# A change to a kernel

A Trainium2 kernel in raw Bass. Each change is traced through the code before it is run; then its result is given, and at the end why.

## The inputs

From the reference program:

~~~python
kernel_name = 'mk_dlrm_tower_d1_rec_r8_170c80'
~~~

The reference program's inputs, by name, type and shape:

~~~text
r_dense_t: float32 [512, 256]
ids: int32 [512, 26]
tbl_0: float32 [1250, 64]
tbl_1: float32 [12500, 64]
tbl_2: float32 [125000, 64]
tbl_3: float32 [12500, 64]
tbl_4: float32 [1250, 64]
tbl_5: float32 [1000, 64]
tbl_6: float32 [12500, 64]
tbl_7: float32 [1250, 64]
tbl_8: float32 [12500, 64]
tbl_9: float32 [125000, 64]
tbl_10: float32 [1000, 64]
tbl_11: float32 [1000, 64]
tbl_12: float32 [1250, 64]
tbl_13: float32 [12500, 64]
tbl_14: float32 [12500, 64]
tbl_15: float32 [12500, 64]
tbl_16: float32 [12500, 64]
tbl_17: float32 [1000, 64]
tbl_18: float32 [1000, 64]
tbl_19: float32 [1250, 64]
tbl_20: float32 [1000, 64]
tbl_21: float32 [125000, 64]
tbl_22: float32 [1000, 64]
tbl_23: float32 [1250, 64]
tbl_24: float32 [1000, 64]
tbl_25: float32 [1000, 64]
W_top1: float32 [768, 512]
b_top1: float32 [512]
W_top2: float32 [512, 256]
b_top2: float32 [256]
W_top3: float32 [256, 1]
L0_rec_Wd: float32 [128, 256]
L0_rec_gd: float32 [128]
L0_rec_bd: float32 [128]
L0_rec_Ws: float32 [128, 64]
L0_rec_gs: float32 [128]
L0_rec_bs: float32 [128]
L0_rec_Wsi: float32 [32, 26]
L0_rec_gsi: float32 [32]
L0_rec_bsi: float32 [32]
L0_rec_Wl: float32 [512, 528]
L0_rec_gl: float32 [512]
L0_rec_bl: float32 [512]
~~~

## The kernel

This version passes the check below. Parts that the changes do not touch are left out, as marked.

~~~python
from contextlib import ExitStack
import concourse.bass as bass
from concourse import mybir
F32 = mybir.dt.float32
I32 = mybir.dt.int32
ALU = mybir.AluOpType
ACT = mybir.ActivationFunctionType
AX = mybir.AxisListType.X
P = 128
BATCH, NSP, DSP = 512, 26, 64
E, PROJ = 128, 32
FLIN, FOUT = 512, 384
DENSE, H1, H2 = 256, 512, 256
EPS = 1e-5
BLOCKS, BU, HS, US = 4, 4, 64, 16
UNITS = BLOCKS * BU
BS = 2 * HS
SLOTS = HS * NSP // P
ALL_SLOTS = BLOCKS * SLOTS
NEW = ((0, 4), (4, 7), (7, 10), (10, 13))
SPAN = 6
KD, KZ, K1, K2 = DENSE // P, FOUT // P, H1 // P, H2 // P
COLS = PROJ + 1
CW = 5
FIRST = [1, 5, 9, 15, 20, 25, 30]
ROWS = [PROJ + 1 - i for i in FIRST]
BASE = [0] + [PROJ + 2 + sum(ROWS[1:q]) for q in range(1, 7)]
KL = BASE[6] + ROWS[6]
EXTRA = PROJ
LAST = BLOCKS - 1
LINEAR = BU + 2
PS = BS // 2
FIRST_IDS = 2 * NEW[0][1]
NA = PROJ + 2
GQ = 8
HD_STEPS = (4, 5, 9, 13)
GROUPS = ((0, 1), (1, 1), (2, 1), (LAST, 2), (LAST, 2))
NG = len(GROUPS)
WIDTHS = (KD * E, E, P, SLOTS * PROJ, SLOTS * SPAN, 1, PROJ, CW * PROJ, CW, 1, CW, 1, CW, 1, 2 * KZ)
SMALL = [sum(WIDTHS[:n]) for n in range(len(WIDTHS) + 1)]
LATE_WIDTHS = (P, H2, H2, H2 // 2, H2 // 2)
LATE = [sum(LATE_WIDTHS[:n]) for n in range(len(LATE_WIDTHS) + 1)]
SP_RELAYS, POOL_RELAYS = (0, 2, 4), (1, 3, 5, 6)
def first_sample(c):
    return P * c // NSP
def pieces(j):
    out = []
    for c in range(SLOTS):
        lo = max(US * j, first_sample(c))
        hi = min(US * j + US - 1, (P * c + P - 1) // NSP)
        if lo <= hi:
            out.append((c, lo, hi + 1))
    return out
def tower(nc, table, ids, small, rows, bs_rows, dense, wl, w1, w2, late, out):
    with ExitStack() as ctx:
        def sb(name, shape, dt=F32):
            return ctx.enter_context(nc.sbuf_tensor(name, shape, dt))
        def ps(name):
            return ctx.enter_context(nc.psum_tensor(name, [P, 512], F32))
        def sem(name):
            return ctx.enter_context(nc.semaphore(name))
# ... lines 62 to 90 left out
        B = sb("B", [P, 2, US * PROJ])
# ... lines 92 to 118 left out
        U = sb("U", [P, 2, US * PROJ])
# ... lines 120 to 123 left out
        T = sb("T", [P, 2, 2, US, 2 + PROJ])
# ... lines 125 to 178 left out
        def zs_of(k):
            b, g = GROUPS[k]
            n = 7 * CW * (BS // g)
            at = max(0, k - LAST) * n
            return Zs[:, b % 2, at:at + n].rearrange("p (c s) -> p c s", s=BS // g)
        def zt_of(k):
            b, g = GROUPS[k]
            n = CW * (BS // g)
            at = max(0, k - LAST) * n
            return Zt[:, b, at:at + n].rearrange("p (c s) -> p c s", s=BS // g)
        def z_places(u, gq):
            k = u // BU if u < BU * LAST else LAST + u % BU // 2
            lo = 2 * US * (u % (BU // GROUPS[k][1])) + GQ * gq
            bank = psZ if u < UNITS - 1 else psU
            return (zs_of(k)[:, 0:COLS, lo:lo + GQ].rearrange("p c s -> p s c"),
                    bank[gq * PROJ:(gq + 1) * PROJ, 0:GQ * COLS].rearrange("p (s c) -> p s c", s=GQ))
        def relay(queue, k, q, landed):
            queue.dma_start(zt_of(k)[BASE[q]:BASE[q] + ROWS[q], :, :],
                            zs_of(k)[FIRST[q] - 1:PROJ, CW * q:CW * (q + 1), :]).then_inc(landed, 16)
        block = ctx.enter_context(nc.Block())
        @block.sync
        def _(sp):
# ... lines 201 to 223 left out
            for k in range(NG):
                n = P // GROUPS[k][1]
                at = k * BS if k < LAST else LAST * BS + (k - LAST) * PS
                sp.wait_ge(y_ready, k + 1)
                sp.dma_start(out[at:at + n, :], y_all[0:n, k:k + 1]).then_inc(d_out, 16)
# ... lines 229 to 248 left out
        def _(pe):
            def transposes(u):
                b, (lo, hi) = u // BU, NEW[u % BU]
                pe.wait_ge(sT_ready, u) if u else pe.wait_ge(wsT_ready, 1)
                for n, c in enumerate(range(lo, hi)):
                    pe.wait_ge(gathered[SLOTS * b + c], 32)
                    mm = pe.transpose(psT[:, n * P:(n + 1) * P], g_sb[:, SLOTS * b + c, :], eye_sb)
                mm.then_inc(tr_done, 1)
            def norms(u):
                lo, hi = NEW[u % BU]
                pe.wait_ge(sT_ready, u + 1)
                if u == 0:
                    pe.wait_ge(gram_ready, 2)
                else:
                    pe.wait_ge(A_mul, u)
                for n in range(hi - lo):
                    mm = pe.matmul(psG[:, n * P:(n + 1) * P], sT[:, u % 2, n * P:(n + 1) * P], gram[:, :],
                                   start=True, stop=True)
                mm.then_inc(G_done, 1)
            def mix(u):
                b, j = u // BU, u % BU
                pe.wait_ge(s_scaled, u + 1)
                if u == 0:
                    pe.wait_ge(wsi_ready, 1)
                    pe.wait_ge(bias_kept, 1)
                else:
                    pe.wait_ge(U_ready, u)
                ps_ = pieces(j)
# ... lines 277 to 282 left out
            def project(u):
                last = u == UNITS - 1
                if last:
                    pe.wait_ge(B_added, 2 * u - 1)
                    pe.matmul(psB[0][:, :].rearrange("p (s j) -> p s j", j=PROJ), bs_sb[0:1, 0:E],
                              wsum[:, :].rearrange("p (o j) -> p o j", o=1).broadcast_to([1, US, PROJ]),
                              start=True, stop=False)
                pe.wait_ge(U_ready, u + 1)
                if u == 0:
                    pe.wait_ge(w_prep, 5)
                else:
                    pe.wait_ge(B_added, 2 * u)
                for h in range(2):
                    pe.matmul(psB[h][:, :], ws_g[h * DSP:(h + 1) * DSP, :], U[h * DSP:(h + 1) * DSP, u % 2, :],
                              start=not (last and h == 0), stop=True).then_inc(B_done, 1)
            def inner(u):
                pe.wait_ge(x_in, u + 1)
                if u == 0:
                    pe.wait_ge(xT_ready, 1)
                elif u == UNITS - 1:
                    pe.wait_ge(U_ready, UNITS)
                else:
                    pe.wait_ge(Z_kept, 4 * u)
                bank = psZ if u < UNITS - 1 else psU
                for quarters in ((0, 1, 2, 3),) if u < UNITS - 1 else ((0, 1), (2, 3)):
                    pe.wait_ge(T_ready, 2 * u + 1 + quarters[-1] // 2)
                    for n in range(GQ):
                        for gq in quarters:
                            h, s = gq // 2, (gq % 2) * GQ + n
                            mm = pe.matmul(bank[gq * PROJ:(gq + 1) * PROJ, n * COLS:(n + 1) * COLS],
                                           T[:, u % 2, h, s, 2:2 + PROJ], T[:, u % 2, h, s, 0:COLS],
                                           start=True, stop=True)
                            if n == GQ - 1:
                                mm.then_inc(Z_done, 1)
            def linear(k, lo=0, hi=CW):
                b, g = GROUPS[k]
                s, w = P // g, FLIN // g
                if lo == 0:
                    if k < LAST:
                        pe.wait_ge(d_zt[k], 7 * 16)
                        if k:
                            pe.wait_ge(h2_added, k)
                        else:
                            pe.wait_ge(x1_ready, 1)
                            pe.wait_ge(m_kept, 1)
                    else:
                        pe.wait_ge(d_zt[k], len(SP_RELAYS) * 16)
                        pe.wait_ge(d_zt_pool[k - LAST], len(POOL_RELAYS) * 16)
                        if k == LAST:
                            pe.wait_ge(sT_ready, UNITS)
                        else:
                            pe.wait_ge(T_ready, 2 * UNITS)
                for jj in range(lo, hi):
                    for n in range(g):
                        mm = pe.matmul(psL[k][n * s:(n + 1) * s, 0:w], zt_of(k)[0:KL, jj, :], wl_g[0:KL, jj, n * w:(n + 1) * w],
                                       start=(jj == 0), stop=(jj == CW - 1))
                if hi == CW:
                    mm.then_inc(W_done, 1)
            def turn_z(k):
                g = GROUPS[k][1]
                pe.wait_ge(zc_ready, k + 1)
                if k < LAST:
                    pe.wait_ge(hd_ready, (2, 3, 4)[k])
                elif k == LAST:
                    pe.wait_ge(A_mul, UNITS)
                for c in range(KZ if g == 1 else 2):
                    mm = pe.transpose(psQ[k][:, c * P:(c + 1) * P], zc[:, c * P:(c + 1) * P], eye_sb)
                mm.then_inc(ztr_done, 1)
            def place(c, g):
                n, tiles = divmod(c, K1 // g)
                return slice(tiles * P + n * (P // g), tiles * P + (n + 1) * (P // g))
            def top1(k, lo=0, hi=KZ):
                g = GROUPS[k][1]
                s, w = P // g, H1 // g
                if lo == 0:
                    pe.wait_ge(zT_ready, k + 1)
                    pe.wait_ge(z_squared, min(k, LAST) + 1)
                    if k == 0:
                        pe.wait_ge(w1_ready, KZ)
                    if k == NG - 1:
                        pe.wait_ge(h2_added, LAST)
                for c in range(lo, hi):
                    for n in range(g):
                        mm = pe.matmul(psF[k][n * s:(n + 1) * s, 0:w], zT[:, place(c, g)],
                                       w1_g[:, c, n * w:(n + 1) * w], start=(c == 0), stop=(c == KZ - 1))
                if hi == KZ:
                    mm.then_inc(h1_done, 1)
            def turn_h(k):
                g = GROUPS[k][1]
                pe.wait_ge(h1_ready, k + 1)
                for c in range(K1 // g):
                    mm = pe.transpose(psR[k][:, c * P:(c + 1) * P], h1[:, c * P:(c + 1) * P], eye_sb)
                mm.then_inc(htr_done, 1)
            def layer2(k):
                g = GROUPS[k][1]
                s, w = P // g, H2 // g
                pe.wait_ge(h1T_ready, k + 1)
                if k == 0:
                    pe.wait_ge(d_w2, 16)
                if k == NG - 1:
                    pe.wait_ge(z_squared, NG)
                for c in range(K1):
                    for n in range(g):
                        mm = pe.matmul(psO[k][n * s:(n + 1) * s, 0:w], h1T[:, place(c, g)],
                                       w2_sb[:, c, n * w:(n + 1) * w], start=(c == 0), stop=(c == K1 - 1))
                mm.then_inc(h2_done, 1)
            def fold(k):
                pe.wait_ge(z_squared, k + 1)
                pe.wait_ge(Z_kept, 4 * UNITS)
                pe.wait_ge(d_late, 16)
                pe.matmul(psS[k][:, 0:1], same_sb, ssq[:, k:k + 1], start=True, stop=True).then_inc(folded, 1)
            def fold_y(k):
                pe.wait_ge(y_summed, k + 1)
                pe.wait_ge(sd_ready, k + 1)
                pe.matmul(psS[k][0:PS, 0:1], same_sb[:, 0:PS], y_part[:, k:k + 1], start=True,
                          stop=True).then_inc(y_folded, 1)
            def dense_part(b):
                if b == 0:
                    pe.wait_ge(d_w1d, 16)
                    pe.wait_ge(bz_ready, 1)
                else:
                    pe.wait_ge(hd_ready, b)
                if b >= 2:
                    pe.wait_ge(h1T_ready, b - 1)
                for k, g, at in ((b, 1, 0),) if b < LAST else ((LAST, 2, 0), (LAST + 1, 2, H1 // 2)):
                    s, w = P // g, H1 // g
                    first = b * P + (k - b) * s
                    for c in range(KD + 1):
                        for n in range(g):
                            mm = pe.matmul(psH[n * s:(n + 1) * s, at:at + w],
                                           dense_sb[:, c, first:first + s] if c < KD else one_r[0:1, 0:s],
                                           w1_sb[:, KZ + c, n * w:(n + 1) * w] if c < KD else bz[0:1, n * w:(n + 1) * w],
                                           start=(c == 0), stop=(c == KD))
                mm.then_inc(hd_done, 1)
            def bias_part():
                pe.wait_ge(d_w1, 16)
                pe.wait_ge(x1_ready, 1)
                for k in range(KZ):
                    pe.matmul(psH[0:1, :], bl_c[:, k:k + 1], w1_sb[:, k, :], start=(k == 0), stop=False)
                pe.matmul(psH[0:1, :], one_r[0:1, 0:1], bs_sb[0:1, E:], start=False, stop=True).then_inc(bz_done, 1)
            def shift_part(lo, hi):
                if lo == 0:
                    pe.wait_ge(am_ready, 1)
                    pe.wait_ge(d_wl, 16)
                for jj in range(lo, hi):
                    mm = pe.matmul(psW[0:NA, :], am[0:KL, jj, :], wl_sb[0:KL, jj, :], start=(jj == 0),
                                   stop=(jj == CW - 1))
                if hi == CW:
                    mm.then_inc(m_done, 1)
            def x_part():
                pe.wait_ge(x_col, 1)
                for s in range(4):
                    mm = pe.transpose(psZ[:, s * P:(s + 1) * P], xn[:, s, :], eye_sb)
                mm.then_inc(x_tr, 1)
            def x_sum():
                pe.matmul(psH[EXTRA:EXTRA + 2, :], ones2[:, :], xT[:, :], start=True, stop=True).then_inc(x1_done, 1)
            pe.wait_ge(d_small, 16)
            pe.wait_ge(w_prep, 2)
            pe.transpose(psT[:, 0:P], ws_c[:, :], eye_sb).then_inc(wsT_done, 1)
            pe.wait_ge(wsT_ready, 1)
            pe.matmul(psG[:, 0:P], wsT[:, :], wsT[:, :], start=True, stop=True).then_inc(gram_done, 1)
            pe.wait_ge(w_prep, 4)
            pe.matmul(psU[0:1, 0:PROJ], sel_sb, wsi_c[:, 0, :], start=True, stop=True).then_inc(wsum_done, 1)
            pe.wait_ge(d_dense, 16)
            for s in range(4):
                for k in range(KD):
                    mm = pe.matmul(psH[:, s * E:(s + 1) * E], dense_sb[:, k, s * P:(s + 1) * P],
                                   wd_sb[:, k, :], start=(k == 0), stop=(k == KD - 1))
            mm.then_inc(x_mul, 1)
            pe.wait_ge(d_bs, 16)
            pe.wait_ge(wsum_ready, 1)
            pe.matmul(psU[:, 0:PROJ], bs_sb[:, 0:E], wsum[:, :], start=True, stop=True).then_inc(bias_done, 1)
            transposes(0)
            norms(0)
            def step(t):
                b, j = (t - LINEAR) // BU, (t - LINEAR) % BU
                late_step = 0 <= b < LAST
                mix(t)
                if t == UNITS - 2:
                    linear(b, 0, 2)
                if t + 1 < UNITS:
                    transposes(t + 1)
                if late_step and j == 1 and t < UNITS - 1:
                    turn_z(b)
                if late_step and j == 2:
                    turn_h(b)
                project(t)
                if t + 1 < UNITS:
                    norms(t + 1)
                else:
                    turn_z(b)
                if t:
                    inner(t - 1)
                if t == 0:
                    x_part()
                if t == 1:
                    shift_part(0, 3)
                if t == 2:
                    shift_part(3, CW)
                    x_sum()
                if t == 3:
                    bias_part()
                if t in HD_STEPS:
                    dense_part(HD_STEPS.index(t))
                if late_step and j == 0:
                    linear(b, 2 if t == UNITS - 2 else 0, CW)
                if late_step and j == 1 and t < UNITS - 1:
                    top1(b)
                if late_step and j == 2:
                    layer2(b)
            for t in range(UNITS):
                step(t)
            top1(LAST - 1, 0, 2)
            inner(UNITS - 1)
            top1(LAST - 1, 2, KZ)
            linear(LAST)
            turn_h(LAST - 1)
            turn_z(LAST)
            layer2(LAST - 1)
            fold(LAST)
            top1(LAST)
            linear(LAST + 1)
            turn_h(LAST)
            turn_z(LAST + 1)
            layer2(LAST)
            top1(LAST + 1)
            fold(LAST + 1)
            fold_y(LAST)
            turn_h(LAST + 1)
            layer2(LAST + 1)
            fold_y(LAST + 1)
        @block.scalar
        def _(act):
            def rows_out(u):
                lo, hi = NEW[u % BU]
                act.wait_ge(tr_done, u + 1)
                if u >= 2:
                    act.wait_ge(G_done, u - 1)
                act.activation(sT[:, u % 2, 0:(hi - lo) * P], psT[:, 0:(hi - lo) * P], ACT.Copy).then_inc(sT_ready, 1)
            def deviation_a(u):
                n = 2 * (NEW[u % BU][1] - NEW[u % BU][0])
                act.wait_ge(A_q, u + 1)
                if u:
                    act.wait_ge(A_r, u)
                act.activation(sdA[:, 0:n], qA[:, 0:n], ACT.Sqrt, bias=eps_c[:, :], scale=1.0 / E).then_inc(A_sd, 1)
            def keep_u(u):
                act.wait_ge(U_done, u + 1)
                if u >= 2:
                    act.wait_ge(B_done, 2 * (u - 1))
                act.activation(U[:, u % 2, :], psU[:, :], ACT.Copy).then_inc(U_ready, 1)
            def squares_b(u, h):
                if u == UNITS - 1 and h == 0:
                    act.wait_ge(B_done, 2 * u + 1)
                    at = psB[0][:, :]
                else:
                    act.wait_ge(B_added, min(2 * u + h + 1, 2 * UNITS - 1))
                    at = B[:, h, :]
                if u:
                    act.wait_ge(B_summed, 2 * (u - 1) + h + 1)
                act.activation(sqB[:, h, :], at, ACT.Square).then_inc(B_squared, 1)
            def deviation_b(u, h):
                act.wait_ge(B_summed, 2 * u + h + 1)
                if u:
                    act.wait_ge(B_recip, 2 * (u - 1) + h + 1)
                act.activation(sdB[:, h, :], ssB[:, h, :], ACT.Sqrt, bias=eps_c[:, :],
                               scale=1.0 / PROJ).then_inc(B_sd, 1)
            def enter_x(u):
                if u == 0:
                    act.wait_ge(xT_ready, 1)
                    act.wait_ge(fills, 2)
                if u >= 2:
                    act.wait_ge(Z_done, 4 * (u - 1))
                act.activation(T[:, u % 2, :, :, 1:2],
                               xT[:, 2 * US * u:2 * US * (u + 1)].rearrange("p (h s o) -> p h s o", h=2, o=1),
                               ACT.Copy).then_inc(x_in, 1)
            def keep_z(u, gq):
                b, j = u // BU, u % BU
                act.wait_ge(Z_done, 4 * u + gq + 1)
                if j == 0 and gq == 0:
                    if b == 0:
                        act.wait_ge(fills, 5)
                    if b >= 2:
                        act.wait_ge(d_zt[b - 2], 7 * 16)
                to, product = z_places(u, gq)
                act.activation(to, product, ACT.Copy).then_inc(Z_kept, 1)
            def keep_zc(k):
                n = FOUT if k < LAST else 2 * P
                act.wait_ge(W_done, k + 1)
                if k:
                    act.wait_ge(ztr_done, k)
                act.activation(zc[:, 0:n], psL[k][:, 0:n], ACT.Copy).then_inc(zc_ready, 1)
            def square_z(k):
                n = FLIN // GROUPS[k][1]
                if k:
                    act.wait_ge(z_squared, k)
                act.activation(z_sq[:, 0:n], psL[k][:, 0:n], ACT.Square,
                               accum_out=ssq[:, k:k + 1]).then_inc(z_squared, 1)
            def keep_zT(k):
                n = FOUT if k < LAST else 2 * P
                act.wait_ge(ztr_done, k + 1)
                if k:
                    act.wait_ge(h1_done, k)
                act.activation(zT[:, 0:n], psQ[k][:, 0:n], ACT.Copy).then_inc(zT_ready, 1)
            def deviation_z(k):
                if k < LAST:
                    act.wait_ge(z_squared, k + 1)
                    at = ssq[:, k:k + 1]
                else:
                    act.wait_ge(folded, k - LAST + 1)
                    at = psS[k][:, 0:1]
                act.activation(sd[:, k:k + 1], at, ACT.Sqrt, bias=eps_c[:, :], scale=1.0 / FLIN).then_inc(sd_ready, 1)
            def relu_h(k):
                n = H1 // GROUPS[k][1]
                act.wait_ge(htr_done, k + 1)
                if k:
                    act.wait_ge(h2_done, k)
                act.activation(h1T[:, 0:n], psR[k][:, 0:n], ACT.Relu).then_inc(h1T_ready, 1)
            def keep_hd(b):
                act.wait_ge(hd_done, b + 1)
                act.activation(hd[:, b, :], psH[:, :], ACT.Copy).then_inc(hd_ready, 1)
            def sum_wl(lo, hi):
                if lo == 0:
                    act.wait_ge(d_wl, 16)
                for jj in range(lo, hi):
                    act.activation(wl_g[:, jj, :], wl_sb[:, jj, :], ACT.Identity,
                                   accum_out=wl_sum[:, jj:jj + 1]).then_inc(wl_summed, 1)
            def scale_wl(lo, hi):
                if lo == 0:
                    act.wait_ge(wl_mean, 1)
                    act.wait_ge(wl_summed, CW)
                for jj in range(lo, hi):
                    act.activation(wl_g[:, jj, :], wl_sb[:, jj, :], ACT.Identity, bias=wl_off[:, jj:jj + 1],
                                   scale=gg[:, jj:jj + 1]).then_inc(wl_scaled, 1)
            act.wait_ge(d_ids, 16)
            act.dma_start(dense_sb[:, :, :], dense).then_inc(d_dense, 16)
            act.dma_start(rows_sb[:, :], rows.broadcast_to([P, rows.shape[1]])).then_inc(d_rows, 16)
            act.dma_start(bs_sb[:, :], bs_rows).then_inc(d_bs, 16)
            act.wait_ge(eps_ready, 1)
            act.activation(first_root[:, :], eps_c[:, :], ACT.Sqrt)
            act.wait_ge(wsT_done, 1)
            act.activation(wsT[:, :], psT[:, 0:P], ACT.Copy).then_inc(wsT_ready, 1)
            act.wait_ge(wsum_done, 1)
            act.activation(wsum[:, :], psU[0:1, 0:PROJ], ACT.Copy).then_inc(wsum_ready, 1)
            act.wait_ge(x_stat, 2)
            act.activation(xsd[:, :], xmv[:, :, 1], ACT.Sqrt, bias=eps_c[:, :]).then_inc(x_sd, 1)
            rows_out(0)
            sum_wl(0, 2)
            deviation_a(0)
            sum_wl(2, CW)
            def step(t):
                b, j = (t - LINEAR) // BU, (t - LINEAR) % BU
                late_step = 0 <= b < LAST
                if late_step and j == 1:
                    keep_zc(b)
                    square_z(b)
                keep_u(t)
                if t + 1 < UNITS:
                    rows_out(t + 1)
                if late_step and j == 1 and t < UNITS - 1:
                    keep_zT(b)
                if late_step and j == 2:
                    relu_h(b)
                if t - 1 in HD_STEPS:
                    keep_hd(HD_STEPS.index(t - 1))
                if t == 4:
                    act.wait_ge(bz_done, 1)
                    act.activation(bz[:, :], psH[0:1, :], ACT.Copy).then_inc(bz_ready, 1)
                squares_b(t, 0)
                squares_b(t, 1)
                if t == 0:
                    act.wait_ge(x_tr, 1)
                    act.activation(xT[:, :], psZ[:, :], ACT.Copy).then_inc(xT_ready, 1)
                enter_x(t)
                if t + 1 < UNITS:
                    deviation_a(t + 1)
                if 0 < t < UNITS - 1:
                    keep_z(t - 1, 0)
                deviation_b(t, 0)
                if t == UNITS - 1:
                    keep_zT(b)
                    deviation_b(t, 1)
                    for gq in range(3):
                        keep_z(t - 1, gq)
                elif t:
                    keep_z(t - 1, 1)
                    keep_z(t - 1, 2)
                    deviation_b(t, 1)
                    keep_z(t - 1, 3)
                else:
                    deviation_b(t, 1)
                if late_step and j == 1 and t < UNITS - 1:
                    deviation_z(b)
                if t == 1:
                    scale_wl(0, 2)
                if t == 2:
                    scale_wl(2, 3)
                if t == 3:
                    act.wait_ge(x1_done, 1)
                    act.wait_ge(fills, 5)
                    act.activation(Zt[EXTRA:EXTRA + 2, 0:LAST, 0:BS],
                                   psH[EXTRA:EXTRA + 2, 0:LAST * BS].rearrange("p (b s) -> p b s", b=LAST),
                                   ACT.Identity, bias=one_row[EXTRA:EXTRA + 2, :])
                    act.activation(Zt[EXTRA:EXTRA + 2, LAST, :].rearrange("p (h c s) -> p h c s", h=2, c=CW)[:, :, 0, :],
                                   psH[EXTRA:EXTRA + 2, LAST * BS:].rearrange("p (h s) -> p h s", h=2),
                                   ACT.Identity, bias=one_row[EXTRA:EXTRA + 2, :]).then_inc(x1_ready, 1)
                    scale_wl(3, CW)
                if t == 4:
                    act.wait_ge(m_shift, 1)
                    act.wait_ge(wl_scaled, CW)
                    act.activation(wl_g[0:NA, 0, :], psW[0:NA, :], ACT.Identity, bias=m_off[0:NA, :],
                                   scale=g_i[0:NA, :]).then_inc(m_kept, 1)
            for t in range(UNITS):
                step(t)
            keep_z(UNITS - 1, 0)
            keep_z(UNITS - 1, 1)
            deviation_z(LAST - 1)
            keep_zc(LAST)
            relu_h(LAST - 1)
            square_z(LAST)
            keep_zT(LAST)
            deviation_z(LAST)
            keep_zc(LAST + 1)
            relu_h(LAST)
            keep_zT(LAST + 1)
            square_z(LAST + 1)
            deviation_z(LAST + 1)
            relu_h(LAST + 1)
        @block.vector
        def _(dve):
            def mult_a(u):
                b, (lo, hi) = u // BU, NEW[u % BU]
                n = hi - lo
                dve.wait_ge(G_done, u + 1)
                dve.tensor_tensor(prod[:, 0:n * P], psG[:, 0:n * P],
                                  g_sb[:, SLOTS * b + lo:SLOTS * b + hi, :].rearrange("p k d -> p (k d)"),
                                  ALU.mult).then_inc(A_mul, 1)
            def sums_a(u):
                n = NEW[u % BU][1] - NEW[u % BU][0]
                dve.wait_ge(A_mul, u + 1)
                dve.tensor_reduce(qA[:, 0:2 * n], prod[:, 0:n * P].rearrange("p (m d) -> p m d", d=DSP), AX,
                                  ALU.add).then_inc(A_sum, 1)
                dve.wait_ge(A_sum, u + 1)
                dve.tensor_scalar(qA[:, 0:2 * n], qA[:, 0:2 * n], 0.0, None, ALU.max).then_inc(A_q, 1)
            def recip_a(u):
                n = NEW[u % BU][1] - NEW[u % BU][0]
                dve.wait_ge(A_sd, u + 1)
                dve.reciprocal(rA[:, 0:2 * n], sdA[:, 0:2 * n]).then_inc(A_r, 1)
            def scale_a(u):
                b, (lo, hi) = u // BU, NEW[u % BU]
                n = hi - lo
                dve.wait_ge(A_r, u + 1)
                s = g_sb[:, SLOTS * b + lo:SLOTS * b + hi, :].rearrange("p k (h d) -> p (k h) d", h=2)
                dve.tensor_tensor(s, s, rA[:, 0:2 * n].rearrange("p (m o) -> p m o", o=1).broadcast_to([P, 2 * n, DSP]),
                                  ALU.mult).then_inc(s_scaled, 1)
            def add_b(u, h):
                dve.wait_ge(B_done, 2 * u + h + 1)
                if u:
                    dve.wait_ge(T_ready, 2 * (u - 1) + h + 1)
                dve.tensor_tensor(B[:, h, :].rearrange("p (s j) -> p s j", j=PROJ),
                                  psB[h][:, :].rearrange("p (s j) -> p s j", j=PROJ),
                                  bias[:, :].rearrange("p (o j) -> p o j", o=1).broadcast_to([P, US, PROJ]),
                                  ALU.add).then_inc(B_added, 1)
            def sums_b(u, h):
                dve.wait_ge(B_squared, 2 * u + h + 1)
                dve.tensor_reduce(ssB[:, h, :], sqB[:, h, :].rearrange("p (s j) -> p s j", j=PROJ), AX,
                                  ALU.add).then_inc(B_summed, 1)
            def recip_b(u, h):
                dve.wait_ge(B_sd, 2 * u + h + 1)
                dve.reciprocal(rB[:, h, :], sdB[:, h, :]).then_inc(B_recip, 1)
            def norm_b(u, h):
                dve.wait_ge(B_recip, 2 * u + h + 1)
                if u >= 2:
                    dve.wait_ge(Z_done, 4 * (u - 1))
                at = psB[0][:, :] if u == UNITS - 1 and h == 0 else B[:, h, :]
                dve.tensor_tensor(T[:, u % 2, h, :, 2:], at.rearrange("p (s j) -> p s j", j=PROJ),
                                  rB[:, h, :].rearrange("p (s o) -> p s o", o=1).broadcast_to([P, US, PROJ]),
                                  ALU.mult).then_inc(T_ready, 1)
            def add_h1(k):
                n = H1 // GROUPS[k][1]
                b, at = GROUPS[k][0], max(0, k - LAST) * n
                dve.wait_ge(sd_ready, k + 1)
                dve.wait_ge(h1_done, k + 1)
                if k < LAST:
                    dve.wait_ge(hd_ready, k + 1)
                else:
                    dve.wait_ge(hd_ready, BLOCKS)
                if k:
                    dve.wait_ge(htr_done, k)
                dve.scalar_tensor_tensor(out=h1[:, 0:n], in0=hd[:, b, at:at + n], scalar=sd[:, k:k + 1],
                                         in1=psF[k][:, 0:n], op0=ALU.mult, op1=ALU.add).then_inc(h1_ready, 1)
                dve.reciprocal(zr[:, k:k + 1], sd[:, k:k + 1]).then_inc(r_ready, 1)
            def add_h2(k):
                n = H2 // GROUPS[k][1]
                b2, w3 = (b2_1, w3_1) if k < LAST else (b2_2, w3_2)
                if k == 0:
                    dve.wait_ge(d_late, 16)
                dve.wait_ge(h2_done, k + 1)
                if k:
                    dve.wait_ge(y_summed, k)
                dve.scalar_tensor_tensor(out=h2[:, 0:n], in0=b2, scalar=sd[:, k:k + 1], in1=psO[k][:, 0:n],
                                         op0=ALU.mult, op1=ALU.add).then_inc(h2_added, 1)
                dve.wait_ge(h2_added, k + 1)
                dve.scalar_tensor_tensor(out=h2w[:, 0:n], in0=h2[:, 0:n], scalar=0.0, in1=w3, op0=ALU.max, op1=ALU.mult,
                                         accum_out=y_part[:, k:k + 1]).then_inc(y_summed, 1)
            def finish_y(k):
                n = P // GROUPS[k][1]
                dve.wait_ge(r_ready, k + 1)
                dve.wait_ge(y_summed, k + 1)
                at = y_part[:, k:k + 1]
                if k >= LAST:
                    dve.wait_ge(y_folded, k - LAST + 1)
                    at = psS[k][0:n, 0:1]
                dve.tensor_tensor(y_all[0:n, k:k + 1], at, zr[0:n, k:k + 1], ALU.mult).then_inc(y_ready, 1)
            dve.memset(eps_c[:, :], EPS).then_inc(eps_ready, 1)
            dve.memset(ones2[:, 0:1], 1.0).then_inc(fills, 1)
            dve.memset(T[:, :, :, :, 0:1], 1.0).then_inc(fills, 1)
            dve.memset(Zs[:, :, COLS * BS:], 0.0).then_inc(fills, 1)
            dve.memset(ones2[:, 1:2], 0.0)
            dve.memset(gram[:, :], 0.0)
            dve.memset(one_r[:, :], 1.0).then_inc(fills, 1)
            dve.memset(Zt[EXTRA:EXTRA + 32, :, :], 0.0).then_inc(fills, 1)
            dve.wait_ge(d_more, 16)
            dve.tensor_tensor(row_id[:, FIRST_IDS:], more_ids[:, 0, :], more_ids[:, 1, :],
                              ALU.add).then_inc(more_added, 1)
            dve.wait_ge(d_small, 16)
            dve.tensor_reduce(ws_mean[:, :], ws_sb, AX, ALU.add).then_inc(w_prep, 1)
            dve.wait_ge(w_prep, 1)
            dve.scalar_tensor_tensor(out=ws_c[:, :], in0=ws_mean[:, :].broadcast_to([P, E]), scalar=-1.0 / E,
                                     in1=ws_sb, op0=ALU.mult, op1=ALU.add).then_inc(w_prep, 1)
            wsi = wsi_f.rearrange("p (c j) -> p c j", c=SLOTS)
            dve.tensor_reduce(wsi_sum[:, :], wsi, AX, ALU.add).then_inc(w_prep, 1)
            dve.wait_ge(w_prep, 3)
            dve.scalar_tensor_tensor(
                out=wsi_c[:, :, :], scalar=-1.0 / PROJ, in1=wsi, op0=ALU.mult, op1=ALU.add,
                in0=wsi_sum[:, :].rearrange("p (c o) -> p c o", o=1).broadcast_to([P, SLOTS, PROJ]),
            ).then_inc(w_prep, 1)
            mask = mask_f.rearrange("p (c w) -> p c w", c=SLOTS)
            def spread(c):
                return dve.tensor_tensor(
                    wsi_x[:, c, :, :], wsi_c[:, c:c + 1, :].broadcast_to([P, SPAN, PROJ]),
                    mask[:, c, :].rearrange("p (w o) -> p w o", o=1).broadcast_to([P, SPAN, PROJ]), ALU.mult)
            dve.wait_ge(w_prep, 4)
            for c in range(4):
                spread(c)
            dve.wait_ge(gram_done, 1)
            for h in range(2):
                hs = slice(h * DSP, (h + 1) * DSP)
                dve.tensor_copy(gram[hs, hs], psG[hs, hs]).then_inc(gram_ready, 1)
            for c in range(4, SLOTS):
                last = spread(c)
            last.then_inc(wsi_ready, 1)
            dve.wait_ge(d_rows, 16)
            dve.tensor_tensor(ws_g[:, :], ws_c[:, :], gs_b, ALU.mult).then_inc(w_prep, 1)
            dve.wait_ge(x_mul, 1)
            for s in range(4):
                last = dve.bn_stats(xstat[:, s, :], psH[:, s * E:(s + 1) * E])
            last.then_inc(x_stat, 1)
            dve.wait_ge(x_stat, 1)
            for s in range(4):
                last = dve.bn_aggr(xmv[:, s, :], xstat[:, s, :])
            last.then_inc(x_stat, 1)
            dve.wait_ge(bias_done, 1)
            dve.tensor_copy(bias[:, :], psU[:, 0:PROJ]).then_inc(bias_kept, 1)
            dve.wait_ge(x_sd, 1)
            dve.reciprocal(xr[:, :], xsd[:, :]).then_inc(x_stat, 1)
            dve.wait_ge(x_stat, 3)
            for s in range(4):
                last = dve.tensor_scalar(xn[:, s, :], psH[:, s * E:(s + 1) * E], xmv[:, s, 0:1], xr[:, s:s + 1],
                                         ALU.subtract, ALU.mult)
            last.then_inc(x_stat, 1)
            mult_a(0)
            sums_a(0)
            recip_a(0)
            scale_a(0)
            dve.wait_ge(x_stat, 4)
            dve.tensor_tensor(xn[:, :, :], xn[:, :, :],
                              gd_b.rearrange("p (o e) -> p o e", o=1).broadcast_to([P, 4, E]), ALU.mult).then_inc(x_stat, 1)
            dve.wait_ge(x_stat, 5)
            dve.tensor_tensor(xn[:, :, :], xn[:, :, :],
                              bd_b.rearrange("p (o e) -> p o e", o=1).broadcast_to([P, 4, E]), ALU.add).then_inc(x_col, 1)
            one_j3 = one_j.rearrange("p (c j) -> p c j", c=CW)
            dve.tensor_scalar(gg[:, :], g_j, g_i, None, ALU.mult).then_inc(am_prep, 1)
            dve.tensor_scalar(dj[:, :, :], one_j3, b_i, None, ALU.mult).then_inc(am_prep, 1)
            def step(t):
                b, j = (t - LINEAR) // BU, (t - LINEAR) % BU
                late_step = 0 <= b < LAST
                if late_step and j == 2:
                    add_h1(b)
                if late_step and j == 3:
                    add_h2(b)
                    finish_y(b)
                if t == 3:
                    dve.wait_ge(m_done, 1)
                    dve.bn_stats(mstat[0:NA, :], psW[0:NA, :]).then_inc(m_prep, 1)
                    dve.wait_ge(m_prep, 1)
                    dve.bn_aggr(mmv[0:NA, :], mstat[0:NA, :]).then_inc(m_prep, 1)
                    dve.wait_ge(m_prep, 2)
                    dve.tensor_scalar(m_off[0:NA, :], mmv[0:NA, 0:1], -1.0, g_i[0:NA, :], ALU.mult,
                                      ALU.mult).then_inc(m_shift, 1)
                if t < UNITS - 1:
                    add_b(t, 0)
                add_b(t, 1)
                if t + 1 < UNITS:
                    mult_a(t + 1)
                    sums_a(t + 1)
                sums_b(t, 0)
                if t + 1 < UNITS:
                    recip_a(t + 1)
                    scale_a(t + 1)
                sums_b(t, 1)
                recip_b(t, 0)
                norm_b(t, 0)
                recip_b(t, 1)
                norm_b(t, 1)
                if t == 0:
                    dve.tensor_scalar(am[:, :, PROJ], at_x, b_i, None, ALU.mult)
                    dve.tensor_scalar(am[:, :, PROJ + 1], b_j, b_i, float(E), ALU.mult, ALU.mult)
                    dve.wait_ge(am_prep, 2)
                    for jj in range(CW):
                        last = dve.scalar_tensor_tensor(out=am[:, jj, 0:PROJ], in0=one_i, scalar=b_j[:, jj:jj + 1],
                                                        in1=dj[:, jj, :], op0=ALU.mult, op1=ALU.add)
                    last.then_inc(am_ready, 1)
                    dve.wait_ge(wl_summed, CW)
                    dve.scalar_tensor_tensor(out=wl_off[:, :], in0=wl_sum[:, :], scalar=-1.0 / FLIN, in1=gg[:, :],
                                             op0=ALU.mult, op1=ALU.mult).then_inc(wl_mean, 1)
                if 3 <= t < 3 + KZ:
                    k = t - 3
                    if k == 0:
                        dve.wait_ge(d_w1, 16)
                    dve.tensor_scalar(w1_g[:, k, :], w1_sb[:, k, :], gl_c[:, k:k + 1], None, ALU.mult).then_inc(w1_ready, 1)
            for t in range(UNITS):
                step(t)
            for u, gq in ((UNITS - 2, 3), (UNITS - 1, 2), (UNITS - 1, 3)):
                dve.wait_ge(Z_done, 4 * u + gq + 1)
                to, product = z_places(u, gq)
                dve.tensor_copy(to, product).then_inc(Z_kept, 1)
            add_h1(LAST - 1)
            add_h2(LAST - 1)
            finish_y(LAST - 1)
            add_h1(LAST)
            add_h2(LAST)
            finish_y(LAST)
            add_h1(LAST + 1)
            add_h2(LAST + 1)
            finish_y(LAST + 1)
def kernel(**inputs):
    import numpy as np
    import concourse.bacc as bacc
    from concourse.bass_utils import run_bass_kernel_spmd
    x = {k: np.asarray(v) for k, v in inputs.items()}
    tables = [x[f"tbl_{n}"] for n in range(NSP)]
    def chunks(a):
        a = a.reshape(BLOCKS, BU, 2, US, NSP).transpose(0, 2, 1, 3, 4).reshape(BLOCKS, 2, SLOTS, P)
        return np.ascontiguousarray(a.transpose(3, 0, 2, 1).reshape(P, 2 * ALL_SLOTS))
    def on_partitions(a):
        return np.ascontiguousarray(a.reshape(-1, P, a.shape[1]).transpose(1, 0, 2))
    def full(a):
        return np.concatenate([a, np.zeros((P - a.shape[0], a.shape[1]), a.dtype)])
    starts = np.cumsum([0] + [t.shape[0] for t in tables[:-1]]).astype(np.int32)
    r = np.arange(SLOTS * P).reshape(SLOTS, P)
    wsi = x["L0_rec_Wsi"].T[r % NSP].transpose(1, 0, 2).reshape(P, SLOTS * PROJ)
    base = np.array([first_sample(c) for c in range(SLOTS)])[:, None]
    mask = (r // NSP - base)[:, :, None] == np.arange(SPAN)
    mask = mask.transpose(1, 0, 2).reshape(P, SLOTS * SPAN).astype(np.float32)
    sel = np.zeros((P, 1), np.float32)
    sel[:NSP, 0] = 1.0
    row_of = np.zeros(P, np.int64)
    col_of = np.full((P, CW), COLS + 1, np.int64)
    for q in range(7):
        for n in range(ROWS[q]):
            row_of[BASE[q] + n] = FIRST[q] + n
            col_of[BASE[q] + n] = np.arange(CW * q, CW * (q + 1))
    i = np.broadcast_to(row_of[:, None], (P, CW))
    j = col_of - 1
    pair = (j >= 1) & (j < i)
    x_pair = (col_of == 1) & (i >= 1)
    none = PROJ * (PROJ + 1) // 2
    at = np.where(pair | x_pair, i * (i - 1) // 2 + j, none)
    wl = x["L0_rec_Wl"].T
    wl = np.concatenate([wl, np.zeros((1, FLIN), wl.dtype)])[at]
    gsi = np.concatenate([np.ones(1, np.float32), x["L0_rec_gsi"]])
    bsi = np.concatenate([np.zeros(1, np.float32), x["L0_rec_bsi"]])
    g_i, b_i = gsi[row_of][:, None], bsi[row_of][:, None]
    g_j, b_j = gsi[np.where(pair, j, 0)], bsi[np.where(pair, j, 0)]
    one_i = (row_of[:, None] == np.arange(1, PROJ + 1)).astype(np.float32)
    one_j = (np.where(pair, j, 0)[:, :, None] == np.arange(1, PROJ + 1)).astype(np.float32).reshape(P, CW * PROJ)
    one_row = np.zeros((P, 1), np.float32)
    one_row[EXTRA + 1] = 1.0
    w1 = x["W_top1"]
    cols = np.concatenate([x["L0_rec_gl"][:FOUT].reshape(KZ, P), x["L0_rec_bl"][:FOUT].reshape(KZ, P)]).T
    same = (np.arange(P)[:, None] % PS == np.arange(P) % PS).astype(np.float32)
    ends = [np.repeat(v.reshape(g, H2 // g), P // g, axis=0) for g in (1, 2)
            for v in (x["b_top2"].reshape(-1), x["W_top3"].reshape(-1))]
    ws2 = np.concatenate([x["L0_rec_Ws"].T, x["L0_rec_Ws"].T])
    arrays = {
        "table": np.concatenate(tables, axis=0),
        "ids": np.concatenate([a[:, lo:hi] for lo, hi in ((0, FIRST_IDS), (FIRST_IDS, 2 * ALL_SLOTS))
                               for a in (chunks(x["ids"]), chunks(np.broadcast_to(starts, (BATCH, NSP))))], axis=1),
        "small": np.concatenate([
            on_partitions(x["L0_rec_Wd"].T).reshape(P, KD * E), ws2, np.eye(P, dtype=np.float32), wsi, mask, sel,
# ... lines 983 to 992 left out
    args = [nc.dram_tensor(f"in_{n}", a.shape, mybir.dt.from_np(a.dtype), kind="ExternalInput").ap()
            for n, a in arrays.items()]
    out = nc.dram_tensor("out_y", (BATCH, 1), F32, kind="ExternalOutput").ap()
# ... lines 996 to 999 left out
~~~

## The check

Each version is built for the chip and then run in the instruction-level simulator with its race detector on. The run must end, and the outputs must be finite and agree with the reference within bounds. A version can fail by a data race, a semaphore race, a deadlock, NaN or inf, wrong values, a read of memory that it has not written, or a refusal by the build. The simulator fills memory that was never written with NaN and refuses most reads of bytes that still belong to an earlier tile.

## Change 1, to the kernel above

~~~diff
--- before.py
+++ after.py
@@ -454,6 +454,7 @@
             pe.matmul(psU[:, 0:PROJ], bs_sb[:, 0:E], wsum[:, :], start=True, stop=True).then_inc(bias_done, 1)
             transposes(0)
             norms(0)
+            transposes(1)
             def step(t):
                 b, j = (t - LINEAR) // BU, (t - LINEAR) % BU
                 late_step = 0 <= b < LAST
@@ -461,15 +462,13 @@
                 if t == UNITS - 2:
                     linear(b, 0, 2)
                 if t + 1 < UNITS:
-                    transposes(t + 1)
+                    norms(t + 1)
                 if late_step and j == 1 and t < UNITS - 1:
                     turn_z(b)
                 if late_step and j == 2:
                     turn_h(b)
                 project(t)
-                if t + 1 < UNITS:
-                    norms(t + 1)
-                else:
+                if t + 1 == UNITS:
                     turn_z(b)
                 if t:
                     inner(t - 1)
@@ -490,6 +489,8 @@
                     top1(b)
                 if late_step and j == 2:
                     layer2(b)
+                if t + 2 < UNITS:
+                    transposes(t + 2)
             for t in range(UNITS):
                 step(t)
             top1(LAST - 1, 0, 2)
@@ -628,6 +629,7 @@
             rows_out(0)
             sum_wl(0, 2)
             deviation_a(0)
+            rows_out(1)
             sum_wl(2, CW)
             def step(t):
                 b, j = (t - LINEAR) // BU, (t - LINEAR) % BU
@@ -636,8 +638,6 @@
                     keep_zc(b)
                     square_z(b)
                 keep_u(t)
-                if t + 1 < UNITS:
-                    rows_out(t + 1)
                 if late_step and j == 1 and t < UNITS - 1:
                     keep_zT(b)
                 if late_step and j == 2:
@@ -647,14 +647,14 @@
                 if t == 4:
                     act.wait_ge(bz_done, 1)
                     act.activation(bz[:, :], psH[0:1, :], ACT.Copy).then_inc(bz_ready, 1)
+                if t + 1 < UNITS:
+                    deviation_a(t + 1)
                 squares_b(t, 0)
                 squares_b(t, 1)
                 if t == 0:
                     act.wait_ge(x_tr, 1)
                     act.activation(xT[:, :], psZ[:, :], ACT.Copy).then_inc(xT_ready, 1)
                 enter_x(t)
-                if t + 1 < UNITS:
-                    deviation_a(t + 1)
                 if 0 < t < UNITS - 1:
                     keep_z(t - 1, 0)
                 deviation_b(t, 0)
@@ -691,6 +691,8 @@
                     act.wait_ge(wl_scaled, CW)
                     act.activation(wl_g[0:NA, 0, :], psW[0:NA, :], ACT.Identity, bias=m_off[0:NA, :],
                                    scale=g_i[0:NA, :]).then_inc(m_kept, 1)
+                if t + 2 < UNITS:
+                    rows_out(t + 2)
             for t in range(UNITS):
                 step(t)
             keep_z(UNITS - 1, 0)
@@ -879,16 +881,16 @@
                     dve.wait_ge(m_prep, 2)
                     dve.tensor_scalar(m_off[0:NA, :], mmv[0:NA, 0:1], -1.0, g_i[0:NA, :], ALU.mult,
                                       ALU.mult).then_inc(m_shift, 1)
+                if t + 1 < UNITS:
+                    mult_a(t + 1)
+                    sums_a(t + 1)
                 if t < UNITS - 1:
                     add_b(t, 0)
                 add_b(t, 1)
                 if t + 1 < UNITS:
-                    mult_a(t + 1)
-                    sums_a(t + 1)
-                sums_b(t, 0)
-                if t + 1 < UNITS:
                     recip_a(t + 1)
                     scale_a(t + 1)
+                sums_b(t, 0)
                 sums_b(t, 1)
                 recip_b(t, 0)
                 norm_b(t, 0)
~~~

### Trace

1. The hunks.
- PE prelude: `transposes(1)` is added after `norms(0)` (psT, `gathered`, `sT_ready`, `tr_done`).
- PE step: `norms(t + 1)` moves ahead of `project(t)` (sT, psG, `A_mul`, `G_done`). `turn_z(b)` keeps its place for t = 15. `transposes(t + 2)` goes to the end of the step.
- ACT prelude: `rows_out(1)` follows `deviation_a(0)`.
- ACT step: `rows_out(t + 1)` leaves, `deviation_a(t + 1)` moves before `squares_b` (qA, sdA), and `rows_out(t + 2)` ends the step.
- DVE step: `mult_a`/`sums_a` go before `add_b`, and `sums_b(t, 0)` goes after `scale_a`.

2. Counts. Transposes run as 0, 1, then t+2 for t=0..13, giving 2..15. That is 16 `tr_done` increments. `rows_out` has the same list, so `sT_ready` ends at 16, which `linear(LAST)` needs. Norms are 0 and 1..15. No unit is missed or repeated.

3. Can `transposes(t+2)` overwrite psT while ACT reads it? It has `pe.wait_ge(sT_ready, u)`: u=1 waits for 1 (`rows_out(0)`), u=2 for 2 (`rows_out(1)`), u=8 for 8, u=15 for 15. Each names the completed previous copy. `wsT_ready` guarded the first use of psT.

4. Is two-slot sT overrun now that copies run further ahead? `rows_out(2)` waits `G_done` 1, the end of norms(0), before writing slot 0. `rows_out(3)` waits 2 and `rows_out(15)` waits 14, the end of norms(13), for slot 1. `norms(t+1)` itself waits `sT_ready` t+2. Both directions are ordered.

5. psG: `norms(u)` waits `A_mul` u, the previous DVE read. norms(1) waits 1, norms(9) waits 9, norms(15) waits 15. `mult_a(u)` waits `G_done` u+1. The bank never has a writer beside its reader.

6. Does the prelude form a cycle? `deviation_a(0)` needs `A_q` 1, from DVE after norms(0), which PE issues before transposes(1). transposes(1) needs only `sT_ready` 1 and its gathers. `rows_out(1)` then needs `tr_done` 2. DVE needs nothing later from ACT than `A_sd` 1. No cycle.

7. Step 0: mix(0) uses `s_scaled` 1 from the DVE prelude. norms(1) needs `sT_ready` 2 and `A_mul` 1, both from preludes. DVE then runs mult_a(1), sums_a(1), and waits `B_done` 1 and 2 from project(0). ACT gives keep_u(0), then deviation_a(1), which needs `A_q` 2, available before add_b. recip_a(1) has `A_sd` 2 without squares_b. sums_b(0,0) follows ACT's squares, which need only add_b. The three orders agree.

8. Does putting `rows_out(t+2)` behind all PE work of step t close a loop at a special step? At t=3, `bias_part` waits `x1_ready`. ACT raises it before `rows_out(5)`, after keep_z(2,*), whose inner(2) precedes bias_part, and after deviation_b(3,1), whose project(3) also does. At t=4 dense_part(0) waits `bz_ready`, raised mid-step. At t=5 it waits `hd_ready` 1, also mid-step. At t=9 `h1T_ready` 1 comes from ACT step 8, and at t=13 the second comes from step 12. No loop.

9. Late work: linear(0) at t=6 needs block 0's `Z_kept` 16, reached in ACT step 4, plus `m_kept` from step 4. At t=7, turn_z and top1 use keep_zc, square_z and keep_zT, all before rows_out(9). At t=8, turn_h needs add_h1(0), at the head of DVE step 8, whose `sd_ready` 1 came in ACT step 7; layer2 needs relu_h(0), mid-step. At t=10, `h2_added` 1 comes from DVE step 9. At t=14 the second comes from step 13. All precede their waits.

10. Scratch reuse. qA: sums_a(t+1) follows recip_a(t), which waited for deviation_a(t). sdA: deviation_a(t+1) waits `A_r` t+1. B: add_b keeps its `T_ready` wait. ssB and sqB keep `B_sd`-based order and `B_summed`. Moving sums_b removes no wait.

11. g_sb is scaled in place: could an early transpose see scaled data? scale_a(u) needs G_done, hence tr_done for u. Units own chunks 0–3, 4–6, 7–9, 10–12. mix(0) reads chunks 0..3 only (first_sample(4)=19), so scale_a(1) touches none of them. mix(1) reads 3..6 after `s_scaled` 2.

12. The tail has norms(15) in step 14 and mix(15) waiting `s_scaled` 16. `turn_z(LAST)` still waits `A_mul` 16. The gathers on the pool queue and parts of mix are left out; nothing printed makes a gather wait on moved work.

13. The riskiest new access is the early `rows_out(t+2)` into sT, closed by `act.wait_ge(G_done, u - 1)`, with the matching psT write closed by `sT_ready`. The queue orders fit together at every special step, so a pass is forecast.

Verdict before the run: it passes the check (chance of passing: 91 in 100).

### Result

The version passed the check. It also gave the right result on a Trainium2 chip.

## Why change 1 passed

A near version deadlocked:

~~~text
DeadlockException: Deadlock detected!
simulate(): machine quiescent with 24 timeline(s) still parked — deadlock:
  Core 0: ACT waits for PE, PE waits for ACT.
  Core 0: ACT is stuck at I-1748 (EventSemaphore, just before kernel.py:522): tr_done (Sem201) is 5 and must be >= 6. PE I-695 (Matmult, kernel.py:255) would add 1, but comes 7 instructions after I-685, where PE is stuck; 10 more instructions would add to it.
  Core 0: PE is stuck at I-685 (Matmult, kernel.py:421): x1_ready (Sem186) is 0 and must be >= 1. ACT I-1753 (Activation, kernel.py:687) would add 1, but comes 4 instructions after I-1748, where ACT is stuck.
[cut]
~~~

From that version to this one:

~~~diff
--- before.py
+++ after.py
@@ -673,6 +673,4 @@
                 if late_step and j == 1 and t < UNITS - 1:
                     deviation_z(b)
-                if t + 2 < UNITS:
-                    rows_out(t + 2)
                 if t == 1:
                     scale_wl(0, 2)
@@ -694,4 +692,6 @@
                     act.activation(wl_g[0:NA, 0, :], psW[0:NA, :], ACT.Identity, bias=m_off[0:NA, :],
                                    scale=g_i[0:NA, :]).then_inc(m_kept, 1)
+                if t + 2 < UNITS:
+                    rows_out(t + 2)
             for t in range(UNITS):
                 step(t)
~~~

The version could most easily have broken at step 3. PE now issues `transposes(t + 2)` at the end of the step, so `transposes(5)` comes after `bias_part()`, which has `pe.wait_ge(x1_ready, 1)`. ACT's `rows_out(5)` needs `act.wait_ge(tr_done, u + 1)`, that is 6.

In this version ACT runs the `t == 3` block first. Its second activation does `.then_inc(x1_ready, 1)`. It needs only `x1_done`, from `x_sum()` in PE step 2, and `fills`; the earlier ACT work of step 3 needs `inner(2)` and `project(3)`, which PE issues before `bias_part()`. PE therefore gets past `bias_part()`, issues `transposes(5)`, and `rows_out(5)` at the end of the ACT step is met.

The near version put `rows_out(t + 2)` ahead of the `t == 1` to `t == 4` blocks. Its message shows the cycle: ACT waits with `tr_done` at 5, which is the sum of `transposes(0)` to `transposes(4)`, while PE I-685 waits with `x1_ready` at 0, and ACT I-1753, which would raise it, comes 4 instructions after the stuck I-1748.

The rule comes from the code and the message: each engine takes its own stream in order, so an increment placed behind a wait cannot release what that wait depends on. The data stay safe through `act.wait_ge(G_done, u - 1)` for sT and `pe.wait_ge(sT_ready, u)` for psT.

The trace in hindsight. Step 8 decided it: at t=3 it placed the `x1_ready` increment before `rows_out(5)` and checked what ACT needs before it, which is exactly the cycle the near version fell into. Step 13 ranked the sT write as the riskiest access, but the run of the near version shows the tighter margin was that placement.



Step 12 rested partly on left-out lines, for the gathers and the rest of mix. The pass, in the simulator and with the right result on the chip, settles that doubt for this version as run.

To carry over. When a producer such as `transposes(t + 2)` moves to the end of one engine's step, check each one-off wait ahead of it, here `x1_ready` in `bias_part()`, and confirm that the other engine raises it before it waits for the moved producer.
